# A change to a kernel

A Trainium2 kernel in raw Bass. Each change is traced through the code before it is run; then its result is given, and at the end why.

## The inputs

The reference program's inputs, by name, type and shape:

~~~text
x: float32 [32, 64, 1024]
itok_B_0_2: int32 [32]
itok_B_0_15: int32 [32]
itok_B_0_7: int32 [32]
condB_coeff: float32 [32]
mask_Bx4096x4096_ik1: int32 [32, 1024, 1024]
L0_cond_W: float32 [1024, 1024]
L0_cond_lora_A: float32 [5, 1024, 32]
L0_cond_lora_B_w: float32 [1024, 32]
L1_cond_weights: float32 [16, 64, 64]
L2_cond_W: float32 [1024, 1024]
L2_cond_Wr: float32 [8, 1024]
L2_cond_A: float32 [8, 16, 1024]
L2_cond_B: float32 [8, 1024, 16]
L3_cond_W: float32 [1024, 1024]
L3_cond_b: float32 [1024]
~~~

## The kernel

This version passes the check below. Parts that the changes do not touch are left out, as marked.

~~~python
from contextlib import ExitStack
import concourse.bass as bass
from concourse import mybir
F32 = mybir.dt.float32
F32R = mybir.dt.float32r
BF16 = mybir.dt.bfloat16
I32 = mybir.dt.int32
U32 = mybir.dt.uint32
ALU = mybir.AluOpType
ACT = mybir.ActivationFunctionType
AX = mybir.AxisListType
P = 128
SCRATCH = 1024
def layers_kernel(nc, x, picks, lang, coeff, mask, w0, bw, labelers, m2ext, b2, w3t, w1, bias, out):
    NB, TOK, D = x.shape
    PAIRS = NB // 2
    KT = D // P
    HALF = D // 2
    NEXT = m2ext.shape[1]
    E = 8
    R = (NEXT - D - E) // E
    ER = E * R
    RL = bw.shape[1]
    NPV = NEXT + 2 * RL
    NV = 256
    V0 = NPV - NV
    PX = D - V0
    A0 = PX + E
    LOW0 = A0 + ER
    STEPS = 2 * KT
    RING = 8
    AHEAD = 4
    LANG_BIAS = 5.0
    cuts = [0, 388, 774, NEXT]
    assert NEXT == 1160 and NPV == 1224 and ER == P and 4 * RL == P and STEPS == 16
    base = nc.sbuf_base + (-nc.sbuf_base) % 32
    place = [base]
    def at(name, shape, dt, offset=None):
        if offset is None:
            offset = place[0]
            size = 2 if dt == BF16 else 4
            for n in shape[1:]:
                size *= n
            place[0] += size + (-size) % 32
        return nc.alloc_sbuf_tensor_at(name, shape, dt, offset=offset), offset
    pv_hi, _ = at("pv_hi", [P, KT, NPV], F32R)
    pv_lo, _ = at("pv_lo", [P, KT, NPV], F32R)
    bs, _ = at("bs", [P, NEXT], F32R)
    q_lo, o_m2 = at("q_lo", [P, KT, D], F32R)
    q_raw, _ = at("q_raw", [P, KT, D], F32, o_m2)
    x3n, _ = at("x3n", [P, HALF], F32)
    gated, _ = at("gated", [P, E, R], F32)
    low, _ = at("low", [P, 4, RL], F32)
    gt_hi, _ = at("gt_hi", [P, P], F32R)
    gt_lo, _ = at("gt_lo", [P, P], F32R)
# ... lines 56 to 58 left out
    q_hi, _ = at("q_hi", [P, KT, D], F32R)
    x3t, _ = at("x3t", [P, KT, 6, TOK], F32R)
    m2_hi, _ = at("m2_hi", [P, KT, NEXT], F32R, o_m2)
    m2_lo, o = at("m2_lo", [P, KT, NEXT], F32R, o_m2_lo)
    m2_raw, _ = at("m2_raw", [P, KT, NEXT], F32, o)
    assert o_m2_lo + 4 * KT * NEXT <= place[0]
    b2_hi, _ = at("b2_hi", [P, D], F32R)
    b2_lo, o = at("b2_lo", [P, D], F32R)
    b2_raw, _ = at("b2_raw", [P, D], F32, o)
    x_in, o = at("x_in", [P, D], F32)
    last_out = [at(f"last_out{h}", [P, HALF], F32, o + 4 * HALF * h)[0] for h in range(2)]
    yt, o_yt = at("yt", [P, KT, 2, P], F32R)
    bw_raw, _ = at("bw_raw", [P, KT, RL], F32, o_yt)
    out_sb, _ = at("out_sb", [P, HALF], F32)
    sign, o_ring = at("sign", [P, RING, 2, HALF], F32R)
    mask_in, _ = at("mask_in", [P, RING, 2, HALF], I32, o_ring)
    m0_hi, m0_lo, m0_raw = [], [], []
# ... lines 76 to 80 left out
    ident, _ = at("ident", [P, P], F32)
    g, _ = at("g", [P, P], F32)
    a_raw, _ = at("a_raw", [P, 2, KT, RL], F32)
    low_t, _ = at("low_t", [P, P], F32R)
    picks_sb, _ = at("picks_sb", [1, 2, NB], I32)
    lang_i, _ = at("lang_i", [P, PAIRS], I32)
    lang_f, _ = at("lang_f", [P, PAIRS], F32)
    coeff_sb, _ = at("coeff_sb", [P, PAIRS], F32)
    lang_hot, _ = at("lang_hot", [P, PAIRS, E], BF16)
    iota, _ = at("iota", [P, E], F32)
    logits, _ = at("logits", [P, E], F32)
    top, _ = at("top", [P, E], F32)
    top_at, _ = at("top_at", [P, E], U32)
    top_f, _ = at("top_f", [P, 2], F32)
    ex, _ = at("ex", [P, 1], F32)
    den, _ = at("den", [P, 1], F32)
    rden, _ = at("rden", [P, 1], F32)
    w_a, _ = at("w_a", [P, 1], F32)
    w_b, _ = at("w_b", [P, 1], F32)
    gate_a, _ = at("gate_a", [P, E], F32)
    gate_b, _ = at("gate_b", [P, E], F32)
    gates, _ = at("gates", [P, E], F32)
    assert place[0] <= nc.sbuf_top, place[0]
    ctx = ExitStack()
    with ctx:
        def bank(name):
            return ctx.enter_context(nc.psum_tensor(name, [P, 512], F32))
        def sem(name):
            return ctx.enter_context(nc.semaphore(name))
        r0, r1, r2 = bank("r0"), bank("r1"), bank("r2")
        c_ps = [bank("c0"), bank("c1")]
        d_base, d_m0, d_m1 = bank("d_base"), bank("d_m0"), bank("d_m1")
        set_ps = [[c_ps[0], c_ps[1], d_base], [r0, r1, r2]]
        back_ps = [d_base, d_m0, d_m1]
        spare_ps = [r0, r2, c_ps[0]]
        ident_ok = sem("ident_ok")
        tables_in = sem("tables_in")
        tables_ok = sem("tables_ok")
        m2_in = [sem(f"m2_in{k}") for k in range(KT)]
        m2_diag, m2_hi_ok, m2_lo_ok = sem("m2_diag"), sem("m2_hi_ok"), sem("m2_lo_ok")
        m0_in = [sem("m0_in0"), sem("m0_in1")]
        m0_diag, m0_hi_ok, m0_lo_ok, m0_used = sem("m0_diag"), sem("m0_hi_ok"), sem("m0_lo_ok"), sem("m0_used")
        m2_used = sem("m2_used")
        bw_in = sem("bw_in")
        p_hi_ok, p_lo_ok = sem("p_hi_ok"), sem("p_lo_ok")
# ... lines 126 to 131 left out
        y_done, y_hi_ok, y_lo_ok = sem("y_done"), sem("y_hi_ok"), sem("y_lo_ok")
        v_done, low_ok = sem("v_done"), sem("low_ok")
        low_t_done, low_hi_ok, low_lo_ok = sem("low_t_done"), sem("low_hi_ok"), sem("low_lo_ok")
        lora_done, route, ex_ok, gated_ok = sem("lora_done"), sem("route"), sem("ex_ok"), sem("gated_ok")
        top_wait = sem("top_wait")
        gt_done, gt_hi_ok, gt_lo_ok = sem("gt_done"), sem("gt_hi_ok"), sem("gt_lo_ok")
        x3_done, x3n_ok = sem("x3_done"), sem("x3n_ok")
        x3t_done, x3t_hi_ok, x3t_lo_ok = sem("x3t_done"), sem("x3t_hi_ok"), sem("x3t_lo_ok")
        mask_ok = [sem(f"mask_ok{s}") for s in range(RING)]
        sign_even, sign_odd, slice_used = sem("sign_even"), sem("sign_odd"), sem("slice_used")
        bias_in, out_step, out_ok, stored = sem("bias_in"), sem("out_step"), sem("out_ok"), sem("stored")
        x_v = x.rearrange("(n b) c f -> n (b c) f", b=2)
        out_v = out.rearrange("(n b) c (h f) -> n h (b c) f", b=2, h=2)
        mask_v = mask.rearrange("(n b) (k p) (h f) -> n h k p b f", b=2, p=P, h=2)
        bias_v = bias.rearrange("(h a f) -> h a f", h=2, a=1)
        w0_v = w0.rearrange("(k p) (i c) -> i p k c", p=P, c=P)
# ... lines 148 to 150 left out
        def pair_of(view, t):
            return view[bass.ds(t, 1)]
        def y_half(yh):
            return yt[:, 4 * yh:4 * yh + 4]
        def in4(ps):
            return ps[:, :].rearrange("p (k n) -> p k n", k=4)
        def pair_a(tile):
            return tile[:, :, NEXT:NPV].rearrange("p k (b r) -> p b k r", b=2)
        q_first = [0, 1]
        q_at = {0: [2], 5: [3], 7: [4], 10: [5], 12: [6], 14: [7]}
        block = ctx.enter_context(nc.Block())
        @block.sync
        def _(sp):
            def load_x(t):
                sp.dma_start(x_in[:, :], pair_of(x_v, t).rearrange("a p f -> p (a f)")).then_inc(x_ok, 16)
# ... lines 166 to 170 left out
            def load_a(t):
                for b in range(2):
                    c = sp.value_load(picks_sb[0:1, 1, bass.ds(2 * t + b, 1)],
                                      min_val=0, max_val=labelers.shape[0] - 1)
                    sp.dma_start(a_raw[:, b, :, :].rearrange("p k r -> p (k r)"),
                                 labelers[bass.ds(c, 1)].rearrange("a p n -> p (a n)")).then_inc(a_in, 16)
            def load_mask(q, s):
                sp.dma_start(mask_in[:, s % RING, :, :],
                             pair_of(mask_v[:, s // KT, s % KT], q).rearrange("a p b f -> p (a b) f"))\
                    .then_inc(mask_ok[s % RING], 16)
            def load_bias(half, out_sb=out_sb):
                sp.dma_start(out_sb[:, :], bias_v[half].to_broadcast([P, HALF])).then_inc(bias_in, 16)
            def store(q, half, out_sb=out_sb):
                sp.dma_start(pair_of(out_v[:, half], q).rearrange("a p f -> p (a f)"), out_sb[:, :])\
                    .then_inc(stored, 16)
            sp.dma_start(m0_raw[0][:, :, :], w0_v[0]).then_inc(m0_in[0], 16)
            for k in range(KT):
                sp.dma_start(m2_raw[:, k, :], m2_v[k]).then_inc(m2_in[k], 16)
                if k == 0:
                    sp.dma_start(m0_raw[1][:, :, :], w0_v[1]).then_inc(m0_in[1], 16)
            sp.dma_start(bw_raw[:, :, :], bw_v).then_inc(bw_in, 16)
            sp.dma_start(b2_raw[:, :], b2).then_inc(b2_in, 16)
            sp.wait_ge(tables_in, 48)
            load_a(0)
            load_x(0)
            with sp.Fori(1, KT // 2) as i2:
                for j in range(2):
                    sp.wait_ge(m0_used, 2 * i2 + j - 1)
                    sp.dma_start(m0_raw[j][:, :, :],
                                 pair_of(w0_v, 2 * i2 + j).rearrange("a p k c -> p (a k) c")).then_inc(m0_in[j], 16)
# ... lines 201 to 213 left out
            load_a(1)
            for s in range(4, RING):
                load_mask(0, s)
            def iteration(t, prefetch, more):
                q = t - 1
                for s in range(STEPS):
                    if s == 0 and not more:
                        load_bias(1, last_out[1])
                    if s == 3 and prefetch:
                        sp.wait_ge(y_done, 2 * t + 2)
                        load_x(t + 1)
                        load_g(t + 1)
                        sp.wait_ge(a_lo_ok, t + 1)
                        load_a(t + 1)
                    if s < STEPS - RING or more:
                        sp.wait_ge(slice_used, STEPS * q + s + 1)
                        load_mask(q if s < STEPS - RING else q + 1, (s + RING) % STEPS)
                    if s == 9:
                        sp.wait_ge(out_ok, 2 * q + 2)
                        store(q, 0, out_sb if more else last_out[0])
                    if s == 11 and more:
                        sp.wait_ge(stored, 16 * (2 * q + 1))
                        load_bias(1)
                sp.wait_ge(out_ok, 2 * q + 3)
                store(q, 1, out_sb if more else last_out[1])
                if prefetch:
                    sp.wait_ge(stored, 16 * (2 * q + 2))
                    load_bias(0)
                elif more:
                    sp.wait_ge(y_done, 2 * t + 2)
                    load_bias(0, last_out[0])
            with sp.Fori(1, PAIRS - 1) as t:
                iteration(t, True, True)
            iteration(PAIRS - 1, False, True)
            iteration(PAIRS, False, False)
            sp.wait_ge(stored, 16 * 2 * PAIRS)
        @block.gpsimd
        def _(pool):
            nc.gpsimd.memset(ident[:, :], 0.0).then_inc(ident_ok, 1)
            nc.gpsimd.memset(g[:, :], 0.0).then_inc(g_zero, 1)
            pool.wait_ge(ident_ok, 1)
            nc.gpsimd.affine_select(out=ident[:, :], in_=ident[:, :], compare_op=ALU.not_equal, fill=1.0,
                                    base=0, pattern=[[-1, P]], channel_multiplier=1).then_inc(ident_ok, 1)
        @block.scalar
        def _(act):
            def hi(dst, src, scale=1.0):
                return nc.scalar.activation(dst, src, ACT.Copy, scale=scale)
            act.dma_start(picks_sb[:, :, :], picks.rearrange("(a i) n -> a i n", a=1)).then_inc(tables_in, 16)
            act.dma_start(lang_i[:, :], lang).then_inc(tables_in, 16)
            act.dma_start(coeff_sb[:, :], coeff).then_inc(tables_in, 16)
            for k in range(KT):
                if k < 2:
                    act.wait_ge(m0_diag, k + 1)
                    hi(m0_hi[k][:, :, :], m0_raw[k][:, :, :]).then_inc(m0_hi_ok, 1)
                act.wait_ge(m2_diag, k + 1)
                hi(m2_hi[:, k, :], m2_raw[:, k, :]).then_inc(m2_hi_ok, 1)
            def a_hi(t):
                act.wait_ge(a_in, 32 * (t + 1))
                if not (isinstance(t, int) and t == 0):
                    act.wait_ge(v_done, t)
                hi(pair_a(pv_hi), a_raw[:, :, :, :]).then_inc(a_hi_ok, 1)
            a_hi(0)
            act.wait_ge(b2_in, 16)
            hi(b2_hi[:, :], b2_raw[:, :]).then_inc(b2_hi_ok, 1)
            def p_hi(i, j):
                act.wait_ge(m0_used, i + 1)
                for c in range(3):
                    w = cuts[c + 1] - cuts[c]
                    dst = pv_hi[:, bass.ds(i, 1), cuts[c]:cuts[c + 1]].rearrange("p a n -> p (a n)")
                    hi(dst, set_ps[j][c][:, 0:w]).then_inc(p_hi_ok, 1)
            with act.Fori(0, KT // 2 - 1) as i2:
                for j in range(2):
                    p_hi(2 * i2 + j, j)
                    act.wait_ge(m0_diag, 2 * i2 + j + 3)
                    hi(m0_hi[j][:, :, :], m0_raw[j][:, :, :]).then_inc(m0_hi_ok, 1)
            p_hi(KT - 2, 0)
            act.wait_ge(bw_in, 16)
            for c in range(3):
                ins = hi(m0_hi[0][:, :, RL * c:RL * c + RL], bw_raw[:, :, :], scale=0.5)
            ins.then_inc(m0_hi_ok, 1)
            p_hi(KT - 1, 1)
            def y_hi(t, yh, ps):
                act.wait_ge(y_done, 2 * t + yh + 1)
                hi(y_half(yh)[:, :, 0, :], in4(ps)).then_inc(y_hi_ok, 1)
            def q_upper(k):
                act.wait_ge(q_diag, k + 1)
                hi(q_hi[:, k, :], q_raw[:, k, :]).then_inc(q_hi_ok, 1)
            def to_sign(q, s):
                act.wait_ge(mask_ok[s % RING], 16 * (2 * q + s // RING + 1))
                nc.scalar.activation(sign[:, s % RING, :, :], mask_in[:, s % RING, :, :], ACT.Copy,
                                     scale=2.0, bias=-1.0).then_inc(sign_odd, 1)
# ... lines 305 to 314 left out
            def x3t_hi(t, h):
                act.wait_ge(x3t_done, 2 * t + h + 1)
                hi(x3t[:, 4 * h:4 * h + 4, 1:3, :],
                   r1[:, :].rearrange("p (k b n) -> p k b n", k=4, b=2)).then_inc(x3t_hi_ok, 1)
            def x3_out(t, h):
                act.wait_ge(x3_done, 2 * t + h + 1)
                if h == 1:
                    act.wait_ge(x3t_done, 2 * t + 1)
                if h == 0:
                    nc.scalar.activation(x3n[:, :], c_ps[0][:, :], ACT.Copy).then_inc(x3n_ok, 1)
                else:
                    nc.scalar.activation(x3n[:, 0:HALF - PX], c_ps[1][:, 0:HALF - PX], ACT.Copy)
                    nc.scalar.activation(x3n[:, HALF - PX:HALF], r0[:, 0:PX], ACT.Copy).then_inc(x3n_ok, 1)
            def iteration(t, front, back, prefetch, more):
                q = t - 1
                if front and back:
                    y_hi(t, 0, r2)
                    x3t_hi(q, 1)
                    y_hi(t, 1, r0)
                for s in range(STEPS):
                    if back and s % 2 == 1 and (s + AHEAD < STEPS or more):
                        to_sign(q if s + AHEAD < STEPS else q + 1, (s + AHEAD) % STEPS)
                    if front and s == 6:
                        act.wait_ge(low_t_done, t + 1)
                        hi(low_t[:, :], r1[:, 0:P]).then_inc(low_hi_ok, 1)
                    if prefetch and s == 7:
                        a_hi(t + 1)
                    if front and s == 9:
                        act.wait_ge(route, 11 * t + 2)
                        nc.scalar.activation(ex[:, :], top[:, 0:1], ACT.Exp, scale=-1.0, bias=top[:, 1:2])\
                            .then_inc(ex_ok, 1)
                    if front and s == 12:
                        act.wait_ge(gt_done, t + 1)
                        hi(gt_hi[:, :], r2[:, 0:P]).then_inc(gt_hi_ok, 1)
                    if front and s == 13:
                        x3_out(t, 0)
                    if front and s == 15:
                        x3t_hi(t, 0)
                    if back and not front and s == 3:
                        x3t_hi(q, 1)
                    for k in q_at.get(s, []) if not back else []:
                        q_upper(k)
                if front:
                    x3_out(t, 1)
            iteration(0, True, False, True, True)
            with act.Fori(1, PAIRS - 1) as t:
                iteration(t, True, True, True, True)
            iteration(PAIRS - 1, True, True, False, True)
            iteration(PAIRS, False, True, False, False)
        @block.vector
        def _(dve):
            def lo(dst, src, hi_part):
                return nc.vector.tensor_tensor(dst, src, hi_part.bitcast(F32), ALU.subtract)
            def add_diag(tile):
                return nc.vector.tensor_tensor(tile, tile, ident[:, :], ALU.add)
            dve.sem_inc(out_ok, 1)
            dve.wait_ge(ident_ok, 2)
            def m0_diagonal(i):
                dve.wait_ge(m0_in[i], 16)
                add_diag(m0_raw[i][:, i, :]).then_inc(m0_diag, 1)
            def m0_lower(i):
                dve.wait_ge(m0_hi_ok, i + 1)
                lo(m0_lo[i][:, :, :], m0_raw[i][:, :, :], m0_hi[i][:, :, :]).then_inc(m0_lo_ok, 1)
            def m2_diagonal(k):
                dve.wait_ge(m2_in[k], 16)
                add_diag(m2_raw[:, k, P * k:P * k + P]).then_inc(m2_diag, 1)
            m0_diagonal(0)
            m2_diagonal(0)
            m0_lower(0)
            m0_diagonal(1)
            for k in range(KT):
                if k + 1 < KT:
                    m2_diagonal(k + 1)
                dve.wait_ge(m2_hi_ok, k + 1)
                lo(m2_lo[:, k, :], m2_raw[:, k, :], m2_hi[:, k, :]).then_inc(m2_lo_ok, 1)
                if k == 0:
                    m0_lower(1)
            def a_lo(t):
                dve.wait_ge(a_hi_ok, t + 1)
                lo(pair_a(pv_lo), a_raw[:, :, :, :], pair_a(pv_hi)).then_inc(a_lo_ok, 1)
            a_lo(0)
            dve.wait_ge(b2_hi_ok, 1)
            lo(b2_lo[:, :], b2_raw[:, :], b2_hi[:, :]).then_inc(b2_lo_ok, 1)
            dve.wait_ge(tables_in, 48)
            nc.vector.tensor_copy(lang_f[:, :], lang_i[:, :]).then_inc(tables_ok, 1)
# ... lines 400 to 405 left out
            TABLES = 1 + 2 * E
# ... lines 407 to 426 left out
            def make_g(t):
                dve.wait_ge(g_in, 32 * (t + 1))
                add_diag(g[:, :]).then_inc(g_ok, 1)
            def y_lo(t, yh, ps):
                dve.wait_ge(y_hi_ok, 2 * t + yh + 1)
                lo(y_half(yh)[:, :, 1, :], in4(ps), y_half(yh)[:, :, 0, :]).then_inc(y_lo_ok, 1)
# ... lines 433 to 435 left out
            def to_sign(q, s):
                dve.wait_ge(mask_ok[s % RING], 16 * (2 * q + s // RING + 1))
                nc.vector.tensor_scalar(sign[:, s % RING, :, :], mask_in[:, s % RING, :, :], 2.0, -1.0,
                                        ALU.mult, ALU.add).then_inc(sign_even, 1)
# ... lines 440 to 459 left out
            def x3t_lo(t, h):
                dve.wait_ge(x3t_hi_ok, 2 * t + h + 1)
                tiles = slice(4 * h, 4 * h + 4)
                ps = r1[:, :].rearrange("p (k b n) -> p k b n", k=4, b=2)
                lo(x3t[:, tiles, 0:4:3, :], ps, x3t[:, tiles, 1:3, :])
                lo(x3t[:, tiles, 4:6, :], ps, x3t[:, tiles, 1:3, :]).then_inc(x3t_lo_ok, 1)
# ... lines 466 to 483 left out
            def route_gates(t):
# ... lines 485 to 497 left out
                dve.wait_ge(route, 11 * t + 10)
                nc.vector.tensor_tensor(gates[:, :], gate_a[:, :], gate_b[:, :], ALU.add).then_inc(route, 1)
                dve.wait_ge(route, 11 * t + 11)
                nc.vector.tensor_tensor(gated[:, :, :], r0[:, A0:LOW0].rearrange("p (e r) -> p e r", e=E),
                                        gates[:, :].unsqueeze(2).to_broadcast([P, E, R]), ALU.mult)\
                    .then_inc(gated_ok, 1)
            def finish_half(q, h, banks, out_sb):
                n = 4 * (2 * q + h)
                dve.wait_ge(slice_used, STEPS * q + KT * (h + 1))
                dve.wait_ge(bias_in, 16 * (2 * q + h + 1))
                nc.vector.tensor_tensor(out_sb[:, :], banks[0][:, :], out_sb[:, :], ALU.add).then_inc(out_step, 1)
                for part in range(2):
                    for b, ps in enumerate(banks[1:]):
                        mine = slice(TOK * b, TOK * b + TOK)
                        if b == 0:
                            dve.wait_ge(out_step, n + (1 if part == 0 else 2))
                        elif part == 1:
                            dve.wait_ge(out_step, n + 3)
                        ins = nc.vector.scalar_tensor_tensor(
                            out=out_sb[mine, :], in0=ps[TOK * part:TOK * part + TOK, :],
                            scalar=coeff_sb[mine, bass.ds(q, 1)], in1=out_sb[mine, :],
                            op0=ALU.mult, op1=ALU.add)
                        if part == 1 and b == 1:
                            ins.then_inc(out_ok, 1)
                        else:
                            ins.then_inc(out_step, 1)
            def iteration(t, front, back, prefetch, more):
                q = t - 1
                if front and back:
                    y_lo(t, 0, r2)
                    x3t_lo(q, 1)
                    y_lo(t, 1, r0)
                for s in range(STEPS):
                    if back and s % 2 == 0 and (s + AHEAD < STEPS or more):
                        to_sign(q if s + AHEAD < STEPS else q + 1, (s + AHEAD) % STEPS)
                    if front and s == 4:
                        pick_low(t)
                    if front and s == 6:
                        dve.wait_ge(low_hi_ok, t + 1)
                        rows = low_t[2 * RL:3 * RL, :]
                        lo(rows, r1[2 * RL:3 * RL, 0:P], rows).then_inc(low_lo_ok, 1)
                    if back and s == 7:
                        finish_half(q, 0, *((back_ps, out_sb) if front else (spare_ps, last_out[0])))
                    if front and s == 8:
                        route_top(t)
                    if front and s == 9:
                        route_gates(t)
                    if front and s == 12:
                        dve.wait_ge(gt_hi_ok, t + 1)
                        lo(gt_lo[:, :], r2[:, 0:P], gt_hi[:, :]).then_inc(gt_lo_ok, 1)
                    if prefetch and s == 11:
                        a_lo(t + 1)
                    if prefetch and s == 13:
                        make_g(t + 1)
                    if front and s == 15:
                        x3t_lo(t, 0)
                    if back and not front and s == 3:
                        x3t_lo(q, 1)
                    for k in q_at.get(s, []) if not back else []:
                        q_lower(k)
                if back:
                    finish_half(q, 1, back_ps, out_sb if front else last_out[1])
            iteration(0, True, False, True, True)
            with dve.Fori(1, PAIRS - 1) as t:
                iteration(t, True, True, True, True)
            iteration(PAIRS - 1, True, True, False, True)
            iteration(PAIRS, False, True, False, False)
        @block.tensor
        def _(pe):
            mm = nc.tensor.matmul
            def setup_step(j, k, arriving=False):
                hi_t, lo_t = m0_hi[j], m0_lo[j]
                for n, (a, b) in enumerate(((hi_t, m2_hi), (lo_t, m2_hi), (hi_t, m2_lo))):
                    if arriving and n == 0:
                        pe.wait_ge(m0_hi_ok, j + 1)
                        pe.wait_ge(m2_hi_ok, k + 1)
                    elif arriving and n == 1:
                        pe.wait_ge(m0_lo_ok, j + 1)
                    elif arriving:
                        pe.wait_ge(m2_lo_ok, k + 1)
                    for c in range(3):
                        w = cuts[c + 1] - cuts[c]
# ... lines 580 to 607 left out
            def y_part(t, yh, ps):
                if yh == 0:
                    pe.wait_ge(x_ok, 16 * (t + 1))
                    pe.wait_ge(g_ok, t + 1)
                for k in range(4):
                    n = P * (4 * yh + k)
                    ins = mm(ps[:, P * k:P * k + P], x_in[:, n:n + P], g[:, :], start=True, stop=True)
                ins.then_inc(y_done, 1)
# ... lines 616 to 657 left out
            def turn_x3(t, h):
                pe.wait_ge(x3n_ok, 2 * t + h + 1)
                if h == 1:
                    pe.wait_ge(x3t_lo_ok, 2 * t + 1)
                for k in range(4):
                    ins = nc.tensor.transpose(r1[:, P * k:P * k + P], x3n[:, P * k:P * k + P], ident[:, :])
                ins.then_inc(x3t_done, 1)
            def back_step(q, s, banks):
                h, k = s // KT, s % KT
                cols = slice(HALF * h, HALF * h + HALF)
                if s == 0 and banks is back_ps:
                    pe.wait_ge(out_ok, 2 * q + 1)
                elif s == KT:
                    pe.wait_ge(out_ok, 2 * q + (2 if isinstance(q, bass.RuntimeValue) or q < PAIRS - 1 else 1))
                if s == 0 or s == 4:
                    pe.wait_ge(x3t_lo_ok, 2 * q + s // 4 + 1)
                pe.wait_ge(sign_even if s % 2 == 0 else sign_odd, STEPS // 2 * q + s // 2 + 1)
                for b, ps in enumerate(banks[1:]):
                    mm(ps[:, :], x3t[:, k, 2 * b:2 * b + 2, :].rearrange("p l n -> p (l n)"), sign[:, s % RING, b, :],
                       start=(k == 0), stop=(k == KT - 1))
                if s == 0 and banks is spare_ps:
                    pe.wait_ge(x3n_ok, 2 * PAIRS)
                for n, (a, b) in enumerate(((1, q_hi), (1, q_lo), (4, q_hi))):
                    ins = mm(banks[0][:, :], x3t[:, k, a:a + 2, :].rearrange("p b n -> p (b n)"), b[:, k, cols],
                             start=(k == 0 and n == 0), stop=(k == KT - 1 and n == 2))
                ins.then_inc(slice_used, 1)
            fill = [
                [], [("v", 0), ("v", 1), ("v", 2)], [("v", 3), ("v", 4), ("v", 5)], [("v", 6), ("v", 7)],
                [("x3", 0, 0)], [("low",), ("x3", 0, 1)], [("x3", 0, 2)],
# ... lines 687 to 710 left out
            def iteration(t, front):
                q = t - 1
                if front:
                    y_part(t, 0, r2)
                    turn_x3(q, 1)
                    y_part(t, 1, r0)
                for s in range(STEPS):
                    back_step(q, s, spare_ps if not front and s < KT else back_ps)
                    if front:
                        for item in fill[s]:
                            front_work(t, item)
                    elif s == 3:
                        turn_x3(q, 1)
            pe.wait_ge(m0_lo_ok, KT + 1)
            pe.wait_ge(p_lo_ok, 3 * (KT - 1))
            for k in range(KT):
                low_rank_step(k)
# ... lines 728 to 739 left out
def kernel(**inputs):
# ... lines 741 to 743 left out
    def arr(name):
        return np.asarray(inputs[name])
# ... lines 746 to 770 left out
    for name, a in arrays.items():
        a = np.ascontiguousarray(a)
        feed[f"in_{name}"] = a
        args[name] = nc.dram_tensor(f"in_{name}", a.shape, mybir.dt.from_np(a.dtype), kind="ExternalInput").ap()
    args["out"] = nc.dram_tensor("out_x", x.shape, F32, kind="ExternalOutput").ap()
# ... lines 776 to 779 left out
~~~

## The check

Each version is built for the chip and then run in the instruction-level simulator with its race detector on. The run must end, and the outputs must be finite and agree with the reference within bounds. A version can fail by a data race, a semaphore race, a deadlock, NaN or inf, wrong values, a read of memory that it has not written, or a refusal by the build. The simulator fills memory that was never written with NaN and refuses most reads of bytes that still belong to an earlier tile.

## Change 1, to the kernel above

~~~diff
--- before.py
+++ after.py
@@ -30,6 +30,7 @@
     STEPS = 2 * KT
     RING = 8
     AHEAD = 4
+    FIRST = 2
     LANG_BIAS = 5.0
     cuts = [0, 388, 774, NEXT]
     assert NEXT == 1160 and NPV == 1224 and ER == P and 4 * RL == P and STEPS == 16
@@ -43,7 +44,9 @@
                 size *= n
             place[0] += size + (-size) % 32
         return nc.alloc_sbuf_tensor_at(name, shape, dt, offset=offset), offset
-    pv_hi, _ = at("pv_hi", [P, KT, NPV], F32R)
+    pv_hi, o_pv = at("pv_hi", [P, KT, NPV], F32R)
+    last_sign, _ = at("last_sign", [P, KT, 2, HALF], F32R, o_pv)
+    last_mask, _ = at("last_mask", [P, KT, 2, HALF], I32, o_pv)
     pv_lo, _ = at("pv_lo", [P, KT, NPV], F32R)
     bs, _ = at("bs", [P, NEXT], F32R)
     q_lo, o_m2 = at("q_lo", [P, KT, D], F32R)
@@ -112,13 +115,15 @@
         d_base, d_m0, d_m1 = bank("d_base"), bank("d_m0"), bank("d_m1")
         set_ps = [[c_ps[0], c_ps[1], d_base], [r0, r1, r2]]
         back_ps = [d_base, d_m0, d_m1]
-        spare_ps = [r0, r2, c_ps[0]]
+        spare_ps = [c_ps[0], r2, r0]
         ident_ok = sem("ident_ok")
         tables_in = sem("tables_in")
         tables_ok = sem("tables_ok")
         m2_in = [sem(f"m2_in{k}") for k in range(KT)]
         m2_diag, m2_hi_ok, m2_lo_ok = sem("m2_diag"), sem("m2_hi_ok"), sem("m2_lo_ok")
         m0_in = [sem("m0_in0"), sem("m0_in1")]
+        first_in, first_diag, first_hi_ok, first_lo_ok = (sem(n) for n in ("first_in", "first_diag", "first_hi_ok",
+                                                                           "first_lo_ok"))
         m0_diag, m0_hi_ok, m0_lo_ok, m0_used = sem("m0_diag"), sem("m0_hi_ok"), sem("m0_lo_ok"), sem("m0_used")
         m2_used = sem("m2_used")
         bw_in = sem("bw_in")
@@ -139,6 +144,8 @@
         x3t_done, x3t_hi_ok, x3t_lo_ok = sem("x3t_done"), sem("x3t_hi_ok"), sem("x3t_lo_ok")
         mask_ok = [sem(f"mask_ok{s}") for s in range(RING)]
         sign_even, sign_odd, slice_used = sem("sign_even"), sem("sign_odd"), sem("slice_used")
+        last_in = [sem(f"last_in{k}") for k in range(KT)]
+        last_bias, last_m3 = sem("last_bias"), sem("last_m3")
         bias_in, out_step, out_ok, stored = sem("bias_in"), sem("out_step"), sem("out_ok"), sem("stored")
         x_v = x.rearrange("(n b) c f -> n (b c) f", b=2)
         out_v = out.rearrange("(n b) c (h f) -> n h (b c) f", b=2, h=2)
@@ -156,8 +163,10 @@
             return ps[:, :].rearrange("p (k n) -> p k n", k=4)
         def pair_a(tile):
             return tile[:, :, NEXT:NPV].rearrange("p k (b r) -> p b k r", b=2)
+        LAST_ON_DVE = (0, 2)
+        LAST_ON_ACT = (1, 3, 4, 5, 6, 7)
         q_first = [0, 1]
-        q_at = {0: [2], 5: [3], 7: [4], 10: [5], 12: [6], 14: [7]}
+        q_at = {0: [2], 5: [3], 7: [4], 12: [5], 13: [6], 14: [7]}
         block = ctx.enter_context(nc.Block())
         @block.sync
         def _(sp):
@@ -178,16 +187,24 @@
                 sp.dma_start(mask_in[:, s % RING, :, :],
                              pair_of(mask_v[:, s // KT, s % KT], q).rearrange("a p b f -> p (a b) f"))\
                     .then_inc(mask_ok[s % RING], 16)
-            def load_bias(half, out_sb=out_sb):
-                sp.dma_start(out_sb[:, :], bias_v[half].to_broadcast([P, HALF])).then_inc(bias_in, 16)
+            def load_last(k):
+                sp.dma_start(last_mask[:, k, :, :], mask_v[PAIRS - 1, 1, k].rearrange("p b f -> p b f"))\
+                    .then_inc(last_in[k], 16)
+            def load_bias(half, out_sb=out_sb, signal=bias_in):
+                sp.dma_start(out_sb[:, :], bias_v[half].to_broadcast([P, HALF])).then_inc(signal, 16)
             def store(q, half, out_sb=out_sb):
                 sp.dma_start(pair_of(out_v[:, half], q).rearrange("a p f -> p (a f)"), out_sb[:, :])\
                     .then_inc(stored, 16)
-            sp.dma_start(m0_raw[0][:, :, :], w0_v[0]).then_inc(m0_in[0], 16)
+            sp.dma_start(m0_raw[0][:, 0:FIRST, :], w0_v[0][:, 0:FIRST]).then_inc(first_in, 16)
             for k in range(KT):
                 sp.dma_start(m2_raw[:, k, :], m2_v[k]).then_inc(m2_in[k], 16)
                 if k == 0:
+                    sp.dma_start(m0_raw[0][:, FIRST:, :], w0_v[0][:, FIRST:]).then_inc(m0_in[0], 16)
+                elif k == 1:
                     sp.dma_start(m0_raw[1][:, :, :], w0_v[1]).then_inc(m0_in[1], 16)
+            sp.dma_start(picks_sb[:, :, :], picks.rearrange("(a i) n -> a i n", a=1)).then_inc(tables_in, 16)
+            sp.dma_start(lang_i[:, :], lang).then_inc(tables_in, 16)
+            sp.dma_start(coeff_sb[:, :], coeff).then_inc(tables_in, 16)
             sp.dma_start(bw_raw[:, :, :], bw_v).then_inc(bw_in, 16)
             sp.dma_start(b2_raw[:, :], b2).then_inc(b2_in, 16)
             sp.wait_ge(tables_in, 48)
@@ -214,39 +231,52 @@
             load_a(1)
             for s in range(4, RING):
                 load_mask(0, s)
-            def iteration(t, prefetch, more):
+            def iteration(t, prefetch):
                 q = t - 1
                 for s in range(STEPS):
-                    if s == 0 and not more:
-                        load_bias(1, last_out[1])
                     if s == 3 and prefetch:
                         sp.wait_ge(y_done, 2 * t + 2)
                         load_x(t + 1)
                         load_g(t + 1)
                         sp.wait_ge(a_lo_ok, t + 1)
                         load_a(t + 1)
-                    if s < STEPS - RING or more:
-                        sp.wait_ge(slice_used, STEPS * q + s + 1)
-                        load_mask(q if s < STEPS - RING else q + 1, (s + RING) % STEPS)
+                    sp.wait_ge(slice_used, STEPS * q + s + 1)
+                    load_mask(q if s < STEPS - RING else q + 1, (s + RING) % STEPS)
                     if s == 9:
                         sp.wait_ge(out_ok, 2 * q + 2)
-                        store(q, 0, out_sb if more else last_out[0])
-                    if s == 11 and more:
+                        store(q, 0)
+                    if s == 11:
                         sp.wait_ge(stored, 16 * (2 * q + 1))
                         load_bias(1)
-                sp.wait_ge(out_ok, 2 * q + 3)
-                store(q, 1, out_sb if more else last_out[1])
                 if prefetch:
+                    sp.wait_ge(out_ok, 2 * q + 3)
+                    store(q, 1)
                     sp.wait_ge(stored, 16 * (2 * q + 2))
                     load_bias(0)
-                elif more:
-                    sp.wait_ge(y_done, 2 * t + 2)
-                    load_bias(0, last_out[0])
             with sp.Fori(1, PAIRS - 1) as t:
-                iteration(t, True, True)
-            iteration(PAIRS - 1, False, True)
-            iteration(PAIRS, False, False)
-            sp.wait_ge(stored, 16 * 2 * PAIRS)
+                iteration(t, True)
+            iteration(PAIRS - 1, False)
+            sp.wait_ge(y_done, 2 * PAIRS)
+            load_bias(0, last_out[0], last_bias)
+            load_bias(1, last_out[1], last_bias)
+            sp.wait_ge(x3_done, 2 * PAIRS)
+            for k in range(4):
+                load_last(k)
+            sp.wait_ge(out_ok, 2 * PAIRS - 1)
+            store(PAIRS - 2, 1)
+            for k in range(4, KT):
+                load_last(k)
+            sp.wait_ge(out_ok, 2 * PAIRS)
+            store(PAIRS - 1, 0, last_out[0])
+            quarter = HALF // 2
+            for c in range(2):
+                if c == 0:
+                    sp.wait_ge(out_step, 8 * PAIRS + 1)
+                else:
+                    sp.wait_ge(out_ok, 2 * PAIRS + 1)
+                cols = slice(quarter * c, quarter * c + quarter)
+                sp.dma_start(out_v[PAIRS - 1, 1][:, cols], last_out[1][:, cols]).then_inc(stored, 16)
+            sp.wait_ge(stored, 16 * (2 * PAIRS + 1))
         @block.gpsimd
         def _(pool):
             nc.gpsimd.memset(ident[:, :], 0.0).then_inc(ident_ok, 1)
@@ -258,15 +288,17 @@
         def _(act):
             def hi(dst, src, scale=1.0):
                 return nc.scalar.activation(dst, src, ACT.Copy, scale=scale)
-            act.dma_start(picks_sb[:, :, :], picks.rearrange("(a i) n -> a i n", a=1)).then_inc(tables_in, 16)
-            act.dma_start(lang_i[:, :], lang).then_inc(tables_in, 16)
-            act.dma_start(coeff_sb[:, :], coeff).then_inc(tables_in, 16)
+            act.wait_ge(first_diag, 1)
+            hi(m0_hi[0][:, 0:FIRST, :], m0_raw[0][:, 0:FIRST, :]).then_inc(first_hi_ok, 1)
             for k in range(KT):
-                if k < 2:
-                    act.wait_ge(m0_diag, k + 1)
-                    hi(m0_hi[k][:, :, :], m0_raw[k][:, :, :]).then_inc(m0_hi_ok, 1)
                 act.wait_ge(m2_diag, k + 1)
                 hi(m2_hi[:, k, :], m2_raw[:, k, :]).then_inc(m2_hi_ok, 1)
+                if k == 0:
+                    act.wait_ge(m0_in[0], 16)
+                    hi(m0_hi[0][:, FIRST:, :], m0_raw[0][:, FIRST:, :]).then_inc(m0_hi_ok, 1)
+                elif k == 1:
+                    act.wait_ge(m0_diag, 1)
+                    hi(m0_hi[1][:, :, :], m0_raw[1][:, :, :]).then_inc(m0_hi_ok, 1)
             def a_hi(t):
                 act.wait_ge(a_in, 32 * (t + 1))
                 if not (isinstance(t, int) and t == 0):
@@ -284,7 +316,7 @@
             with act.Fori(0, KT // 2 - 1) as i2:
                 for j in range(2):
                     p_hi(2 * i2 + j, j)
-                    act.wait_ge(m0_diag, 2 * i2 + j + 3)
+                    act.wait_ge(m0_diag, 2 * i2 + j + 2)
                     hi(m0_hi[j][:, :, :], m0_raw[j][:, :, :]).then_inc(m0_hi_ok, 1)
             p_hi(KT - 2, 0)
             act.wait_ge(bw_in, 16)
@@ -325,42 +357,45 @@
                 else:
                     nc.scalar.activation(x3n[:, 0:HALF - PX], c_ps[1][:, 0:HALF - PX], ACT.Copy)
                     nc.scalar.activation(x3n[:, HALF - PX:HALF], r0[:, 0:PX], ACT.Copy).then_inc(x3n_ok, 1)
-            def iteration(t, front, back, prefetch, more):
+            def iteration(t, back, prefetch):
                 q = t - 1
-                if front and back:
+                if back:
                     y_hi(t, 0, r2)
                     x3t_hi(q, 1)
                     y_hi(t, 1, r0)
                 for s in range(STEPS):
-                    if back and s % 2 == 1 and (s + AHEAD < STEPS or more):
+                    if back and s % 2 == 1:
                         to_sign(q if s + AHEAD < STEPS else q + 1, (s + AHEAD) % STEPS)
-                    if front and s == 6:
+                    if s == 6:
                         act.wait_ge(low_t_done, t + 1)
                         hi(low_t[:, :], r1[:, 0:P]).then_inc(low_hi_ok, 1)
-                    if prefetch and s == 7:
-                        a_hi(t + 1)
-                    if front and s == 9:
+                    if s == 9:
                         act.wait_ge(route, 11 * t + 2)
                         nc.scalar.activation(ex[:, :], top[:, 0:1], ACT.Exp, scale=-1.0, bias=top[:, 1:2])\
                             .then_inc(ex_ok, 1)
-                    if front and s == 12:
+                    if s == 12:
                         act.wait_ge(gt_done, t + 1)
                         hi(gt_hi[:, :], r2[:, 0:P]).then_inc(gt_hi_ok, 1)
-                    if front and s == 13:
+                    if s == 13:
                         x3_out(t, 0)
-                    if front and s == 15:
+                    if prefetch and s == 14:
+                        a_hi(t + 1)
+                    if s == 15:
                         x3t_hi(t, 0)
-                    if back and not front and s == 3:
-                        x3t_hi(q, 1)
                     for k in q_at.get(s, []) if not back else []:
                         q_upper(k)
-                if front:
-                    x3_out(t, 1)
-            iteration(0, True, False, True, True)
+                x3_out(t, 1)
+            iteration(0, False, True)
             with act.Fori(1, PAIRS - 1) as t:
-                iteration(t, True, True, True, True)
-            iteration(PAIRS - 1, True, True, False, True)
-            iteration(PAIRS, False, True, False, False)
+                iteration(t, True, True)
+            iteration(PAIRS - 1, True, False)
+            to_sign(PAIRS - 1, 5)
+            to_sign(PAIRS - 1, 7)
+            x3t_hi(PAIRS - 1, 1)
+            for k in LAST_ON_ACT:
+                act.wait_ge(last_in[k], 16)
+                nc.scalar.activation(last_sign[:, k, :, :], last_mask[:, k, :, :], ACT.Copy,
+                                     scale=2.0, bias=-1.0).then_inc(sign_odd, 1)
         @block.vector
         def _(dve):
             def lo(dst, src, hi_part):
@@ -369,25 +404,27 @@
                 return nc.vector.tensor_tensor(tile, tile, ident[:, :], ALU.add)
             dve.sem_inc(out_ok, 1)
             dve.wait_ge(ident_ok, 2)
-            def m0_diagonal(i):
-                dve.wait_ge(m0_in[i], 16)
-                add_diag(m0_raw[i][:, i, :]).then_inc(m0_diag, 1)
-            def m0_lower(i):
+            def m0_lower(i, tiles=slice(0, KT)):
                 dve.wait_ge(m0_hi_ok, i + 1)
-                lo(m0_lo[i][:, :, :], m0_raw[i][:, :, :], m0_hi[i][:, :, :]).then_inc(m0_lo_ok, 1)
+                lo(m0_lo[i][:, tiles, :], m0_raw[i][:, tiles, :], m0_hi[i][:, tiles, :]).then_inc(m0_lo_ok, 1)
             def m2_diagonal(k):
                 dve.wait_ge(m2_in[k], 16)
                 add_diag(m2_raw[:, k, P * k:P * k + P]).then_inc(m2_diag, 1)
-            m0_diagonal(0)
+            dve.wait_ge(first_in, 16)
+            add_diag(m0_raw[0][:, 0, :]).then_inc(first_diag, 1)
+            dve.wait_ge(first_hi_ok, 1)
+            lo(m0_lo[0][:, 0:FIRST, :], m0_raw[0][:, 0:FIRST, :], m0_hi[0][:, 0:FIRST, :]).then_inc(first_lo_ok, 1)
             m2_diagonal(0)
-            m0_lower(0)
-            m0_diagonal(1)
             for k in range(KT):
+                dve.wait_ge(m2_hi_ok, k + 1)
+                lo(m2_lo[:, k, :], m2_raw[:, k, :], m2_hi[:, k, :]).then_inc(m2_lo_ok, 1)
                 if k + 1 < KT:
                     m2_diagonal(k + 1)
-                dve.wait_ge(m2_hi_ok, k + 1)
-                lo(m2_lo[:, k, :], m2_raw[:, k, :], m2_hi[:, k, :]).then_inc(m2_lo_ok, 1)
                 if k == 0:
+                    m0_lower(0, slice(FIRST, KT))
+                    dve.wait_ge(m0_in[1], 16)
+                    add_diag(m0_raw[1][:, 1, :]).then_inc(m0_diag, 1)
+                elif k == 1:
                     m0_lower(1)
             def a_lo(t):
                 dve.wait_ge(a_hi_ok, t + 1)
@@ -501,10 +538,13 @@
                 nc.vector.tensor_tensor(gated[:, :, :], r0[:, A0:LOW0].rearrange("p (e r) -> p e r", e=E),
                                         gates[:, :].unsqueeze(2).to_broadcast([P, E, R]), ALU.mult)\
                     .then_inc(gated_ok, 1)
-            def finish_half(q, h, banks, out_sb):
+            def finish_half(q, h, banks, out_sb, last=False):
                 n = 4 * (2 * q + h)
                 dve.wait_ge(slice_used, STEPS * q + KT * (h + 1))
-                dve.wait_ge(bias_in, 16 * (2 * q + h + 1))
+                if last:
+                    dve.wait_ge(last_bias, 32)
+                else:
+                    dve.wait_ge(bias_in, 16 * (2 * q + h + 1))
                 nc.vector.tensor_tensor(out_sb[:, :], banks[0][:, :], out_sb[:, :], ALU.add).then_inc(out_step, 1)
                 for part in range(2):
                     for b, ps in enumerate(banks[1:]):
@@ -521,58 +561,82 @@
                             ins.then_inc(out_ok, 1)
                         else:
                             ins.then_inc(out_step, 1)
-            def iteration(t, front, back, prefetch, more):
+            def iteration(t, back, prefetch):
                 q = t - 1
-                if front and back:
+                if back:
                     y_lo(t, 0, r2)
+                    y_lo(t, 1, r0)
                     x3t_lo(q, 1)
-                    y_lo(t, 1, r0)
                 for s in range(STEPS):
-                    if back and s % 2 == 0 and (s + AHEAD < STEPS or more):
+                    if back and s % 2 == 0:
                         to_sign(q if s + AHEAD < STEPS else q + 1, (s + AHEAD) % STEPS)
-                    if front and s == 4:
+                    if s == 4:
                         pick_low(t)
-                    if front and s == 6:
+                    if s == 6:
                         dve.wait_ge(low_hi_ok, t + 1)
                         rows = low_t[2 * RL:3 * RL, :]
                         lo(rows, r1[2 * RL:3 * RL, 0:P], rows).then_inc(low_lo_ok, 1)
                     if back and s == 7:
-                        finish_half(q, 0, *((back_ps, out_sb) if front else (spare_ps, last_out[0])))
-                    if front and s == 8:
+                        finish_half(q, 0, back_ps, out_sb)
+                    if s == 8:
                         route_top(t)
-                    if front and s == 9:
+                    if s == 9:
                         route_gates(t)
-                    if front and s == 12:
+                    if s == 12:
                         dve.wait_ge(gt_hi_ok, t + 1)
                         lo(gt_lo[:, :], r2[:, 0:P], gt_hi[:, :]).then_inc(gt_lo_ok, 1)
-                    if prefetch and s == 11:
-                        a_lo(t + 1)
                     if prefetch and s == 13:
                         make_g(t + 1)
-                    if front and s == 15:
+                    if prefetch and s == 14:
+                        a_lo(t + 1)
+                    if s == 15:
                         x3t_lo(t, 0)
-                    if back and not front and s == 3:
-                        x3t_lo(q, 1)
                     for k in q_at.get(s, []) if not back else []:
                         q_lower(k)
                 if back:
-                    finish_half(q, 1, back_ps, out_sb if front else last_out[1])
-            iteration(0, True, False, True, True)
+                    finish_half(q, 1, back_ps, out_sb)
+            iteration(0, False, True)
             with dve.Fori(1, PAIRS - 1) as t:
-                iteration(t, True, True, True, True)
-            iteration(PAIRS - 1, True, True, False, True)
-            iteration(PAIRS, False, True, False, False)
+                iteration(t, True, True)
+            iteration(PAIRS - 1, True, False)
+            q = PAIRS - 1
+            to_sign(q, 4)
+            to_sign(q, 6)
+            x3t_lo(q, 1)
+            for k in LAST_ON_DVE:
+                dve.wait_ge(last_in[k], 16)
+                nc.vector.tensor_scalar(last_sign[:, k, :, :], last_mask[:, k, :, :], 2.0, -1.0,
+                                        ALU.mult, ALU.add).then_inc(sign_even, 1)
+            finish_half(q, 0, spare_ps, last_out[0], True)
+            done = last_out[1]
+            steps = 4 * (2 * q + 1)
+            dve.wait_ge(last_m3, 1)
+            cols = slice(0, HALF // 2)
+            nc.vector.tensor_tensor(done[:, cols], back_ps[0][:, cols], done[:, cols], ALU.add).then_inc(out_step, 1)
+            dve.wait_ge(slice_used, STEPS * PAIRS)
+            for part in range(2):
+                for b, ps in enumerate(back_ps[1:]):
+                    mine = slice(TOK * b, TOK * b + TOK)
+                    dve.wait_ge(out_step, steps + (1 if part == 0 else 2 + b))
+                    nc.vector.scalar_tensor_tensor(
+                        out=done[mine, :], in0=ps[TOK * part:TOK * part + TOK, :], scalar=coeff_sb[mine, q:q + 1],
+                        in1=done[mine, :], op0=ALU.mult, op1=ALU.add).then_inc(out_step, 1)
+            dve.wait_ge(out_step, steps + 5)
+            dve.wait_ge(last_m3, 2)
+            nc.vector.tensor_tensor(done[:, HALF // 2:], c_ps[1][:, 0:HALF // 2], done[:, HALF // 2:], ALU.add)\
+                .then_inc(out_ok, 1)
         @block.tensor
         def _(pe):
             mm = nc.tensor.matmul
             def setup_step(j, k, arriving=False):
                 hi_t, lo_t = m0_hi[j], m0_lo[j]
                 for n, (a, b) in enumerate(((hi_t, m2_hi), (lo_t, m2_hi), (hi_t, m2_lo))):
+                    first = j == 0 and k < FIRST
                     if arriving and n == 0:
-                        pe.wait_ge(m0_hi_ok, j + 1)
+                        pe.wait_ge(first_hi_ok if first else m0_hi_ok, j + 1)
                         pe.wait_ge(m2_hi_ok, k + 1)
                     elif arriving and n == 1:
-                        pe.wait_ge(m0_lo_ok, j + 1)
+                        pe.wait_ge(first_lo_ok if first else m0_lo_ok, j + 1)
                     elif arriving:
                         pe.wait_ge(m2_lo_ok, k + 1)
                     for c in range(3):
@@ -662,25 +726,42 @@
                 for k in range(4):
                     ins = nc.tensor.transpose(r1[:, P * k:P * k + P], x3n[:, P * k:P * k + P], ident[:, :])
                 ins.then_inc(x3t_done, 1)
+            def m3_step(k, ps, cols):
+                for n, (a, b) in enumerate(((1, q_hi), (1, q_lo), (4, q_hi))):
+                    ins = mm(ps, x3t[:, k, a:a + 2, :].rearrange("p b n -> p (b n)"), b[:, k, cols],
+                             start=(k == 0 and n == 0), stop=(k == KT - 1 and n == 2))
+                return ins
+            def sign_step(k, banks, signs, to_r0=False):
+                for b, ps in enumerate(banks[1:]):
+                    if to_r0 and b == 1:
+                        pe.wait_ge(x3n_ok, 2 * PAIRS)
+                    ins = mm(ps[:, :], x3t[:, k, 2 * b:2 * b + 2, :].rearrange("p l n -> p (l n)"), signs[:, b, :],
+                             start=(k == 0), stop=(k == KT - 1))
+                ins.then_inc(slice_used, 1)
+            def last_half(q):
+                pe.wait_ge(out_ok, 2 * q + 1)
+                for c, ps in enumerate((back_ps[0], c_ps[1])):
+                    for k in range(4 * c, 4 * c + 4):
+                        if k in LAST_ON_DVE:
+                            pe.wait_ge(sign_even, STEPS // 2 * q + KT // 2 + k // 2 + 1)
+                        else:
+                            pe.wait_ge(sign_odd, STEPS // 2 * q + KT // 2 + LAST_ON_ACT.index(k) + 1)
+                        sign_step(k, back_ps, last_sign[:, k])
+                    for k in range(KT):
+                        ins = m3_step(k, ps[:, 0:HALF // 2], slice(HALF + HALF // 2 * c, HALF + HALF // 2 * (c + 1)))
+                    ins.then_inc(last_m3, 1)
             def back_step(q, s, banks):
                 h, k = s // KT, s % KT
                 cols = slice(HALF * h, HALF * h + HALF)
                 if s == 0 and banks is back_ps:
                     pe.wait_ge(out_ok, 2 * q + 1)
                 elif s == KT:
-                    pe.wait_ge(out_ok, 2 * q + (2 if isinstance(q, bass.RuntimeValue) or q < PAIRS - 1 else 1))
+                    pe.wait_ge(out_ok, 2 * q + 2)
                 if s == 0 or s == 4:
                     pe.wait_ge(x3t_lo_ok, 2 * q + s // 4 + 1)
+                m3_step(k, banks[0][:, :], cols)
                 pe.wait_ge(sign_even if s % 2 == 0 else sign_odd, STEPS // 2 * q + s // 2 + 1)
-                for b, ps in enumerate(banks[1:]):
-                    mm(ps[:, :], x3t[:, k, 2 * b:2 * b + 2, :].rearrange("p l n -> p (l n)"), sign[:, s % RING, b, :],
-                       start=(k == 0), stop=(k == KT - 1))
-                if s == 0 and banks is spare_ps:
-                    pe.wait_ge(x3n_ok, 2 * PAIRS)
-                for n, (a, b) in enumerate(((1, q_hi), (1, q_lo), (4, q_hi))):
-                    ins = mm(banks[0][:, :], x3t[:, k, a:a + 2, :].rearrange("p b n -> p (b n)"), b[:, k, cols],
-                             start=(k == 0 and n == 0), stop=(k == KT - 1 and n == 2))
-                ins.then_inc(slice_used, 1)
+                sign_step(k, banks, sign[:, s % RING], s == 0 and banks is spare_ps)
             fill = [
                 [], [("v", 0), ("v", 1), ("v", 2)], [("v", 3), ("v", 4), ("v", 5)], [("v", 6), ("v", 7)],
                 [("x3", 0, 0)], [("low",), ("x3", 0, 1)], [("x3", 0, 2)],
@@ -714,13 +795,15 @@
                     y_part(t, 0, r2)
                     turn_x3(q, 1)
                     y_part(t, 1, r0)
-                for s in range(STEPS):
-                    back_step(q, s, spare_ps if not front and s < KT else back_ps)
+                for s in range(STEPS if front else KT):
+                    back_step(q, s, back_ps if front else spare_ps)
                     if front:
                         for item in fill[s]:
                             front_work(t, item)
-                    elif s == 3:
+                    elif s == 1:
                         turn_x3(q, 1)
+                if not front:
+                    last_half(q)
             pe.wait_ge(m0_lo_ok, KT + 1)
             pe.wait_ge(p_lo_ok, 3 * (KT - 1))
             for k in range(KT):
~~~

### Trace

1. The hunks in order.
   - `FIRST = 2` is added. `last_sign` and `last_mask` are laid over `pv_hi`.
   - `spare_ps` becomes `[c_ps[0], r2, r0]`.
   - New semaphores: `first_*`, `last_in[k]`, `last_bias`, `last_m3`. `q_at` is rescheduled.
   - SP: W0 tile 0 is loaded in two parts, the tables move to the SP queue, and the tail is rewritten with a split last store.
   - ACT: the start-up order and the `m0_diag` target change, `a_hi` moves to s=14, and the last masks are converted.
   - DVE: the same start-up split, `x3t_lo` goes after both `y_lo`, `a_lo` moves to s=14, and the last half is written out by hand.
   - PE: `setup_step` waits change, and `m3_step`, `sign_step`, `last_half` appear. M3 now runs before the sign product, and `turn_x3` moves to s=1.

2. Overlay size. `last_sign` takes 8·2·512·4 = 32768 bytes and `pv_hi` takes 8·1224·4 = 39168, so it stays inside. The sum of `place` grows by the same 32768, because `at` with an explicit offset returns before advancing? The code advances `place[0]` only under `if offset is None`, so there is no growth.

3. Who still reads `pv_hi` when `load_last` writes it? SP does `sp.wait_ge(x3_done, 2 * PAIRS)`. ACT's `x3_out(t, 1)` uses that value to read both `c_ps[1]` and `r0[:, 0:PX]`, so it marks the last x3 products. The v products precede them on PE, and the Trainium skill (TensorE page) says matmuls complete in program order. `x3_step` and `x3_tail` are left out; nothing printed contradicts this.

4. Start-up. SP loads tiles 0:2 (`first_in`), m2 tile 0, the rest of W0 (`m0_in[0]`=16), then m2 tile 1 and W0[1].
   - DVE: adds the diagonal, `first_diag`=1. ACT: `first_hi_ok`=1. DVE: `first_lo_ok`=1, `m2_diag`=1.
   - ACT: `m2_hi_ok`=1, waits `m0_in[0]`, `m0_hi_ok`=1, then needs `m2_diag` 2.
   - DVE: m2_lo(0), `m2_diag`=2, `m0_lower(0, slice(FIRST, KT))` on `m0_hi_ok` 1, then `m0_diag`=1.
   - ACT at k=1: m2_hi(1), `m0_diag` 1, `m0_hi_ok`=2. DVE at k=1 takes `m2_hi_ok` 2, then `m0_lower(1)` waits 2.

   No cycle appears. DVE's read of the W0 rest has no wait on `m0_in[0]`, but ACT's wait stands before `m0_hi_ok`, which closes it.

5. Does the lost `m0_diag` increment shift later targets? Tile 2 used to be increment 3 and is now 2; `2 * i2 + j + 2` gives 2 at (0,0) and 3 at (0,1). `m0_lo_ok` still counts one per tile, so `KT + 1` stands. The DVE loop is partly left out. In `setup_step`, k=0,1 of j=0 wait on `first_hi_ok`/`first_lo_ok` 1 and k=2 on `m0_hi_ok`/`m0_lo_ok` 1, matching the parts written.

6. Tables. All three loads share `tables_in`, and both SP and DVE wait for 48, the complete sum. SP's `value_load` of picks follows its wait.

7. Moved `a_hi`/`a_lo`. For iteration t, SP at s=3 loads x, g, then a after `a_lo_ok` t+1, which came in iteration t-1. DVE's `make_g(t + 1)` now precedes `a_lo(t + 1)`, but `load_g` precedes `load_a` on SP, so no cycle. ACT reaches s=14 after `x3_out(t, 0)`, fed by PE work needing at most `gt_lo` from DVE s=12. PE's slices 14 and 15 were converted at s=10 and 11. At t=0, `q_upper`/`q_lower` keep the same k order on both engines.

8. Reordered `x3t_lo(q, 1)`. Is `r1` overwritten sooner? PE's low turn follows `("low",)` at fill[5], and `back_step(q, 4)` has already waited for `x3t_lo_ok` 2q+2. `y_lo(t, 1)` needs `y_hi_ok` 2t+2, which needs `x3t_hi(q, 1)` on ACT, never `x3t_lo(q, 1)`. Closed.

9. M3 first in `back_step`. At s=0 the wait on `out_ok` 2q+1 and at s=8 on 2q+2 stand before `m3_step`. In the last pair, q=P-1 with P=PAIRS, M3 writes `c_ps[0]` after `x3t_lo_ok` 2P-1. That follows the transposes, which follow `x3n_ok` 2P-1, ACT's read of `c_ps[0]`. `r2` was last read by `gt_lo`, earlier on DVE than that `x3t_lo`. `r0` is written only after `pe.wait_ge(x3n_ok, 2 * PAIRS)`. All three banks are free.

10. Conversion counts for q=P-1. Slices 0..3 come in iteration P-1, then 4, 6 on DVE and 5, 7 on ACT: `sign_even` and `sign_odd` are both 8q+4. DVE then does k=0, 2: 8q+5, 8q+6, and PE waits `8q + 4 + k//2 + 1`, the same. ACT does 1,3,4,5,6,7: 8q+5..8q+10, and PE uses `LAST_ON_ACT.index(k)+1`, the same. The ring loads for slices 0..7 are issued at s=8..15 of SP's last iteration.

11. Deadlock at the tail? ACT runs slices 5 and 7 before `x3t_hi(P-1, 1)`; their slots free on `slice_used` 16(P-2)+14 and +16, reached in PE iteration P-1. PE's `turn_x3` after s=1 needs slices 0 and 1 only. SP's `x3_done` 2P needs no late store. `finish_half(P-2, 1)` has `bias_in` 16(2P-2), whose load went out at s=11. The chain advances.

12. `last_half`. `out_ok` 2P-1 frees `d_base`, `d_m0`, `d_m1`. The sign sums run k=0..3, then 4..7 in the same banks with start only at k=0. M3 goes to `d_base` columns 0:256, then `c_ps[1]`, freed by `x3n_ok` 2P. `slice_used` ends at 16q+8+8 = 16P. DVE reads `d_base` on `last_m3` 1 and `d_m0`, `d_m1` on 16P while PE writes only `c_ps[1]`; it reads that bank on `last_m3` 2. No bank is shared at once.

13. Output counts. Each `finish_half` adds 4... to be exact, one add and three products step `out_step`, and the fourth product steps `out_ok`. The last half starts at 8P-4; the add gives 8P-3 and four products 8P+1. SP stores columns 0:256 at 8P+1, when they are complete; columns 256:512 await `out_ok` 2P+1. The bias for all 512 columns is in by `last_bias` 32, both loads following `y_done` 2P, the last read of `x_in`. Stores total 2P+1, as the final wait asks.

14. Weighing. No fault was found on the printed lines. The riskiest new access is the mask DMA over `pv_hi`, closed by `sp.wait_ge(x3_done, 2 * PAIRS)`. The forecast is a pass, with some doubt left by the omitted lines.

Verdict before the run: it passes the check (chance of passing: 86 in 100).

### Result

The version passed the check.

## Why change 1 passed

A near version failed with a semaphore race:

~~~text
SemaphoreRace: SP (I-591) increments semaphore 182:bias_in from 480 to 496 and is not ordered after DVE (I-1417)'s wait for it >= 480, which can be met by SP (I-581) (incremented it to 480) and also by this update: on hardware the wait may pass after either.
~~~

From that version to this one (the hunks that bear on the fault; one other is left out):

~~~diff
--- before.py
+++ after.py
@@ -145,5 +145,6 @@
         mask_ok = [sem(f"mask_ok{s}") for s in range(RING)]
         sign_even, sign_odd, slice_used = sem("sign_even"), sem("sign_odd"), sem("slice_used")
-        last_m3 = sem("last_m3")
+        last_in = [sem(f"last_in{k}") for k in range(KT)]
+        last_bias, last_m3 = sem("last_bias"), sem("last_m3")
         bias_in, out_step, out_ok, stored = sem("bias_in"), sem("out_step"), sem("out_ok"), sem("stored")
         x_v = x.rearrange("(n b) c f -> n (b c) f", b=2)
@@ -189,7 +190,7 @@
             def load_last(k):
                 sp.dma_start(last_mask[:, k, :, :], mask_v[PAIRS - 1, 1, k].rearrange("p b f -> p b f"))\
-                    .then_inc(mask_ok[k], 16)
-            def load_bias(half, out_sb=out_sb):
-                sp.dma_start(out_sb[:, :], bias_v[half].to_broadcast([P, HALF])).then_inc(bias_in, 16)
+                    .then_inc(last_in[k], 16)
+            def load_bias(half, out_sb=out_sb, signal=bias_in):
+                sp.dma_start(out_sb[:, :], bias_v[half].to_broadcast([P, HALF])).then_inc(signal, 16)
             def store(q, half, out_sb=out_sb):
                 sp.dma_start(pair_of(out_v[:, half], q).rearrange("a p f -> p (a f)"), out_sb[:, :])\
@@ -257,6 +258,6 @@
             iteration(PAIRS - 1, False)
             sp.wait_ge(y_done, 2 * PAIRS)
-            load_bias(0, last_out[0])
-            load_bias(1, last_out[1])
+            load_bias(0, last_out[0], last_bias)
+            load_bias(1, last_out[1], last_bias)
             sp.wait_ge(x3_done, 2 * PAIRS)
             for k in range(4):
@@ -538,8 +539,11 @@
                                         gates[:, :].unsqueeze(2).to_broadcast([P, E, R]), ALU.mult)\
                     .then_inc(gated_ok, 1)
-            def finish_half(q, h, banks, out_sb):
+            def finish_half(q, h, banks, out_sb, last=False):
                 n = 4 * (2 * q + h)
                 dve.wait_ge(slice_used, STEPS * q + KT * (h + 1))
-                dve.wait_ge(bias_in, 16 * (2 * q + h + 1))
+                if last:
+                    dve.wait_ge(last_bias, 32)
+                else:
+                    dve.wait_ge(bias_in, 16 * (2 * q + h + 1))
                 nc.vector.tensor_tensor(out_sb[:, :], banks[0][:, :], out_sb[:, :], ALU.add).then_inc(out_step, 1)
                 for part in range(2):
@@ -601,12 +605,11 @@
             x3t_lo(q, 1)
             for k in LAST_ON_DVE:
-                dve.wait_ge(mask_ok[k], 32 * PAIRS)
+                dve.wait_ge(last_in[k], 16)
                 nc.vector.tensor_scalar(last_sign[:, k, :, :], last_mask[:, k, :, :], 2.0, -1.0,
                                         ALU.mult, ALU.add).then_inc(sign_even, 1)
-            finish_half(q, 0, spare_ps, last_out[0])
+            finish_half(q, 0, spare_ps, last_out[0], True)
             done = last_out[1]
             steps = 4 * (2 * q + 1)
             dve.wait_ge(last_m3, 1)
-            dve.wait_ge(bias_in, 32 * PAIRS)
             cols = slice(0, HALF // 2)
             nc.vector.tensor_tensor(done[:, cols], back_ps[0][:, cols], done[:, cols], ALU.add).then_inc(out_step, 1)
~~~

The easiest place to break was the early bias load in the new SP tail. The wait just before `load_bias(0, last_out[0], last_bias)` is for `y_done` at `2 * PAIRS`, an early event of the last front iteration. SP's last wait before that one is for `slice_used` at `STEPS * (PAIRS - 1)`, the same count that `finish_half(PAIRS - 2, 1)` takes before its `bias_in` wait. Neither orders the load after that `bias_in` wait, so DVE may still be at it.

In the near version that load incremented `bias_in`. The message gives DVE's wait as 480 = 16·30. By `16 * (2 * q + h + 1)` that is q=14, h=1. So the pair is likely the load issued at s=11 (to 480) and the tail's `load_bias(0, last_out[0])` (to 496), which fits PAIRS = 16.

The rule comes from the message: an increment that is ordered neither after a wait it can also meet nor after the increments which that wait counted is a race. The Trainium skill (DMA page) gives the hardware reason: engine completions of two DMAs in flight on one semaphore can fill each other's count.

Here `signal` sends both tail loads to `last_bias`, whose only wait is for 32, the full sum. `last_in[k]` likewise takes one DMA each.

The kernel before the change kept `bias_in` throughout. Its load into `last_out[0]` was ordered after the `bias_in` wait of `finish_half(PAIRS - 2, 1)` by `sp.wait_ge(out_ok, 2 * q + 3)`; this version no longer has that wait ahead of the load.

The trace in hindsight. The forecast was right. Step 13 came nearest, with `last_bias` 32. However, it checked only that the bias data had arrived and that `x_in` was free. Step 11 named the `bias_in` wait at 16(2P-2) but did not ask whether a tail load could also meet it, so the central risk was never closed.

Step 2 says "grows by the same 32768"; the growth from the overlay is 0, as its own next sentence says.

Step 12 says "while PE writes only `c_ps[1]`". After `last_m3` 1, PE first runs `sign_step` for k=4..7 into `d_m0` and `d_m1`. Only the read of `d_base` overlaps that, in another bank.

Steps 3, 5, 7 and 8 lean on left-out lines; the pass settles their doubts for the simulator only.

To carry over. When a DMA load is moved ahead of the wait that followed its predecessor's consumer, check whether its increment can also meet that consumer's wait. A separate semaphore, waited on only for its full sum, removes that overlap.
